# A change to a kernel

A Trainium2 kernel in raw Bass. Each change is traced through the code before it is run; then its result is given, and at the end why.

## The inputs

The reference program's inputs, by name, type and shape:

~~~text
L0_attn_u: float32 [8, 256, 128]
L0_attn_W_in1: float32 [644, 128]
L0_attn_A_log: float32 [4]
L0_attn_conv_w: float32 [384, 384, 4]
L0_attn_conv_b: float32 [384]
L0_attn_prelu_a: float32 []
L0_attn_W_in2: float32 [256, 128]
L0_attn_W_in3: float32 [128, 256]
L0_attn_ln_g: float32 [256]
L0_attn_ln_b: float32 [256]
L0_ffn_wq: float32 [128, 128]
L0_ffn_wk: float32 [128, 128]
L0_ffn_wv: float32 [128, 128]
L0_ffn_wo: float32 [128, 128]
L0_ffn_w_router: float32 [128, 8]
L0_ffn_wg: float32 [8, 128, 384]
L0_ffn_wu: float32 [8, 128, 384]
L0_ffn_wd: float32 [8, 384, 128]
L0_ffn_g1: float32 [128]
L0_ffn_g2: float32 [128]
L0_c: float32 [8, 128]
L0_wmod: float32 [128, 768]
~~~

## The kernel

This version passes the check below. Parts that the changes do not touch are left out, as marked.

~~~python
import concourse.bass as bass
from concourse import mybir
from contextlib import ExitStack
F = mybir.dt.float32
R = mybir.dt.float32r
ALU = mybir.AluOpType
ACT = mybir.ActivationFunctionType
B, L, D = 8, 256, 128
T = L // 128
DI = 2 * D
NS = 64
NH = 4
HP = DI // NH
CH = DI + 2 * NS
CB = CH // 128
KS = 4
AH, AD = 16, 8
NG = 4
NJ = AH // NG
MROW = 3 * AD
E, HID = 8, 384
HB = HID // 128
LN_EPS, RMS_EPS = 1e-5, 1e-6
NEG = -1e30
GA, SBM, CBM, GB = range(4)
DMA = 16
class Signal:
    def __init__(self, sem, per, back=0):
        self.sem, self.per, self.credit = sem, per, per * back
    def at(self, b, n):
        return b * self.per + (self.credit + n)
def apart(eng, parted):
# ... lines 33 to 53 stand in the diff
        CWH = sb("CWH", [128, CB, KS, CH], R)
        CWL = sb("CWL", [128, CB, KS, CH], R)
        in_w = top.enter_context(nc.semaphore("in_w"))
        in_wd = top.enter_context(nc.semaphore("in_wd"))
        P = [top.enter_context(nc.psum_tensor(f"bank{i}", [128, 512], F)) for i in range(8)]
        with ExitStack() as kept:
            def ks(name, shape, dt=F):
                return sb(name, shape, dt, kept)
            HT = ks("HT", [128, B * L])
            U2 = ks("U2", [128, B * T, DI])
# ... lines 64 to 275 stand in the diff
                        last = pe.matmul(P[3][:, m * B:(m + 1) * B], WMOD[:, m * D:(m + 1) * D], SIL[:],
                                         start=True, stop=True)
                    last.then_inc(mod_ps, 1)
                    pe.wait_ge(silb_done, 1)
                    for b in range(B):
                        if b >= 4:
# ... lines 282 to 288 stand in the diff
                        for n in range(4):
                            last = pe.transpose(P[0][:, n * 128:(n + 1) * 128], XN[:, n, :], IDENT)
                        last.then_inc(ht_ps.sem, 1)
                        pe.wait_ge(ht_ev.sem, ht_ev.at(g, 2))
                        pe.wait_ge(dt_ev.sem, dt_ev.at(g - 1, 1))
# ... lines 294 to 296 left out
                        last.then_inc(dt_ps.sem, 1)
                        for n in range(2):
# ... lines 299 to 311 stand in the diff
                def signal(name, per, back=0):
                    return Signal(main.enter_context(nc.semaphore(name)), per, back)
                def start(eng, *signals):
                    for s in signals:
                        eng.sem_inc(s.sem, s.credit)
# ... lines 317 to 383 left out
                PT = ms("PT", [128, NJ, NG, 3 * 128])
# ... lines 385 to 387 left out
                OT = ms("OT", [128, T, D])
# ... lines 389 to 407 left out
                pv_ev = signal("pv_ev", 2, 1)
                ot_ps = signal("ot_ps", 1, 1)
# ... lines 410 to 423 stand in the diff
                            if stage in stages and stage + step in steps:
                                steps[stage + step](r + SHIFT[stage], (odd + SHIFT[stage]) % 2)
                    one(-1, 1, "A")
                    one(0, 0, "AB")
                    with eng.Fori(0, (B - 2) // 2) as i:
                        one(i * 2 + 1, 1, "ABC")
                        one(i * 2 + 2, 0, "ABC")
                    one(B - 1, 1, "BC")
                    one(B, 0, "C")
                QKT, SC, MAXT, PR, PV, OVT, OTT, PROJ = 0, 4, 16, (17, 20, 24, 28), (23, 27, 31), 32, 34, 35
                USES = 36
                def c_bank(n):
                    return P[5 + n % 3]
# ... lines 437 to 461 left out
                def _(pe):
# ... lines 463 to 510 left out
                    def b_seg(b, p):
                        for t in range(T):
# ... lines 513 to 518 stand in the diff
                                      start=True, stop=True).then_inc(seg_ps.sem, 1)
                    def b_st(b, p):
# ... lines 521 to 557 left out
                            last = pe.transpose(P[2][:, t * 128:(t + 1) * 128], HX[p][:, t, :], IDENT)
                        last.then_inc(hxt_ps.sem, 1)
# ... lines 560 to 566 stand in the diff
                        for n in range(4):
# ... lines 568 to 575 left out
                    def c_s(part):
                        def step(b, p):
# ... lines 578 to 580 left out
                            for n in (2 * part, 2 * part + 1):
# ... lines 582 to 585 left out
                                for i, g in enumerate(gs):
                                    rows = slice(32 * j, 32 * j + 32)
# ... lines 588 to 640 left out
                    def c_o(b, p):
# ... lines 642 to 646 left out
                        last.then_inc(ot_ps.sem, 1)
# ... lines 648 to 657 stand in the diff
                                **{f"Cs{i}": c_s(i) for i in range(6)}, "Cm": c_m,
# ... lines 659 to 661 left out
                def _(act):
                    start(act, conv_ev, xt_ev, seg_ev, st_ev, hnt_ev, hxt_ev, qkv_ev, qkt_a, mt_ev, p_ev,
                          ot_ev)
                    def a_x(b, p):
# ... lines 666 to 670 left out
                    def conv(c):
                        def step(b, p):
                            act.wait_ge(conv_ps.sem, conv_ps.at(b, c + 1))
                            act.wait_ge(conv_out.sem, conv_out.at(b - 1, c + 1))
                            nc.scalar.activation(CV[:, c, :], P[(c + 1) % 2][:, 0:L], ACT.Identity,
                                                 bias=CONVB[:, c:c + 1]).then_inc(conv_ev.sem, 1)
                        return step
# ... lines 678 to 745 left out
                    def c_p(j):
                        def step(b, p):
# ... lines 748 to 759 left out
                    def c_pv(u):
                        def step(b, p):
                            act.wait_ge(ov_ps.sem, ov_ps.at(b - 1, 2))
                            last_j = (1, 2, 4)[u]
                            act.wait_ge(pv_ps.sem, pv_ps.at(b, last_j))
                            nc.scalar.activation(OV[:, u:last_j, :].rearrange("p j l -> p (j l)"),
                                                 c_bank(PV[u])[:, 0:(last_j - u) * L], ACT.Copy
                                                 ).then_inc(ov_ev.sem, 1)
                        return step
                    def c_o(b, p):
                        act.wait_ge(ot_ps.sem, ot_ps.at(b, 1))
# ... lines 771 to 777 stand in the diff
                                 **{f"Cpv{u}": c_pv(u) for u in range(3)}, "Co": c_o})
                @block.vector
                def _(dve):
# ... lines 781 to 784 left out
                    nc.vector.memset(XBL[1][:, :, 0:KS - 1].bitcast(F), 0.0).then_inc(zeroed, 1)
                    nc.vector.memset(V9[:, :, :, AD:AD + 1], 1.0)
                    nc.vector.memset(V9[:, :, :, AD + 1:32], 0.0).then_inc(zeroed, 1)
# ... lines 788 to 790 left out
                    nc.vector.memset(PT[:, 0, 0, 0:1], 0.0).then_inc(zeroed, 1)
# ... lines 792 to 795 left out
                    def a_x(b, p):
# ... lines 797 to 801 left out
                    def conv(c):
                        def step(b, p):
                            dve.wait_ge(conv_ev.sem, conv_ev.at(b, c + 1))
                            dve.wait_ge(conv_out.sem, conv_out.at(b, c))
                            nc.vector.tensor_scalar(PM[:], CV[:, c, :], 0.0, PRELU[:, 0:1], ALU.min,
                                                    ALU.mult).then_inc(conv_neg.sem, 1)
                            dve.wait_ge(conv_neg.sem, conv_neg.at(b, c + 1))
                            nc.vector.scalar_tensor_tensor(out=XC[p][:, c, :], in0=CV[:, c, :], scalar=0.0,
                                                           in1=PM[:], op0=ALU.max, op1=ALU.add
                                                           ).then_inc(conv_out.sem, 1)
                        return step
# ... lines 813 to 940 left out
                    def c_ov(b, p):
                        for t in range(T):
# ... lines 943 to 945 left out
                            nc.vector.reciprocal(rec, o[:, :, :, AD]).then_inc(pv_r.sem, 1)
# ... lines 947 to 949 left out
                            nc.vector.tensor_tensor(O[:, t].rearrange("p (g j) d -> p g j d", j=NJ),
                                                    o[:, :, :, 0:AD],
                                                    rec.unsqueeze(3).to_broadcast([128, NG, NJ, AD]),
                                                    ALU.mult).then_inc(pv_ev.sem, 1)
                    def c_o(b, p):
                        dve.wait_ge(wo_ps.sem, wo_ps.at(b, 1))
# ... lines 956 to 962 stand in the diff
                                 "Co": c_o})
# ... lines 964 to 969 stand in the diff
                                G[t][:], TRI.unsqueeze(1).to_broadcast([128, NH, 128]),
                                DA[:, steps_of(b * 2 + t, 1), :].rearrange("p t h -> p (t h)").unsqueeze(2)
                                .to_broadcast([128, NH, 128]), ALU.mult).then_inc(g_done.sem, 1)
                    def b_seg(b, p):
                        pool.wait_ge(cb_ev.sem, cb_ev.at(b, 1))
                        for t in range(T):
                            pool.wait_ge(seg_ev.sem, seg_ev.at(b, t + 1))
                            nc.gpsimd.tensor_tensor(EL[t][:], EL[t][:],
                                                    CBS[:, t, :].unsqueeze(1).to_broadcast([128, NH, 128]),
                                                    ALU.mult).then_inc(m_done.sem, 1)
# ... lines 980 to 986 left out
                    def power(done, ready, n):
                        def step(b, p):
                            pool.wait_ge(ready.sem, ready.at(b, n))
                            nc.gpsimd.tensor_tensor(RSB[:], VEB[:], HALF[:, 0:T], ALU.pow
                                                    ).then_inc(done.sem, 1)
# ... lines 992 to 1000 left out
                        def step(b, p):
                            for at, n in ((0, 2), (L, 3)):
                                pool.wait_ge(p_ev.sem, p_ev.at(b, 3 * j + n))
                                apart(pool, parted)
                                block = PT[:, j, :, at:at + 128]
                                nc.gpsimd.affine_select(out=block, in_=block, compare_op=ALU.is_ge, fill=0.0,
                                                        base=0, pattern=[[0, NG], [1, 128]],
                                                        channel_multiplier=-1).then_inc(p_sel.sem, 1)
# ... lines 1009 to 1029 left out
        with ExitStack() as moe:
# ... lines 1031 to 1080 left out
            def _(sp):
                start(sp, stored)
                with sp.Fori(0, B // 2) as g:
                    sp.wait_ge(res.sem, res.at(g, 3))
                    sp.dma_start(out[:, steps_of(g * 4, 4), :], RES[:]).then_inc(stored.sem, DMA)
                sp.wait_ge(stored.sem, stored.at(B // 2 - 1, DMA))
            @block.gpsimd
            def _(pool):
                for e in range(E):
                    last = nc.gpsimd.memset(RANK[:, e:e + 1], float(E - e))
# ... lines 1091 to 1097 stand in the diff
                    nc.gpsimd.tensor_tensor(WL[1][:, part], RAW[1][:, part], WH[1][:, part].bitcast(F),
                                            ALU.subtract).then_inc(w_lo_up, 1)
# ... lines 1100 to 1102 left out
            def _(act):
                def norm(g):
# ... lines 1105 to 1107 left out
                def turned(g):
                    act.wait_ge(xft_ps.sem, xft_ps.at(g, 1))
                    nc.scalar.activation(XFT[:], P[0][:], ACT.Copy, scale=G2[:, 0:1]).then_inc(xft_ev.sem, 1)
                    act.wait_ge(xft_ev.sem, xft_ev.at(g, 1))
                    nc.scalar.activation(XFH[:], XFT[:], ACT.Copy).then_inc(xf_hi.sem, 1)
# ... lines 1113 to 1137 left out
            def _(dve):
# ... lines 1139 to 1150 left out
                def turned(g):
                    dve.wait_ge(xf_hi.sem, xf_hi.at(g, 1))
                    nc.vector.tensor_tensor(XFL[:], XFT[:], XFH[:].bitcast(F), ALU.subtract
                                            ).then_inc(xf_lo.sem, 1)
# ... lines 1155 to 1234 left out
                for n, part in enumerate(PARTS):
                    dve.wait_ge(w_hi, 2 * n + 1)
                    nc.vector.tensor_tensor(WL[0][:, part], RAW[0][:, part], WH[0][:, part].bitcast(F),
                                            ALU.subtract).then_inc(w_lo_gate, 1)
# ... lines 1239 to 1245 left out
            def _(pe):
                def turned(g):
                    pe.wait_ge(xf_done.sem, xf_done.at(g, 1))
                    for n in range(NQ):
                        last = pe.transpose(P[0][:, n * 128:(n + 1) * 128], XF[:, n, :], IDENT)
                    last.then_inc(xft_ps.sem, 1)
                def logits(g):
# ... lines 1253 to 1259 stand in the diff
                    def down(e):
# ... lines 1261 to 1299 left out
def kernel(**inputs):
# ... lines 1301 to 1304 left out
    def rows(v):
        return np.ascontiguousarray(np.broadcast_to(v.reshape(1, -1), (128, v.size)))
    def cols(v):
        return np.ascontiguousarray(v.reshape(-1, 128).T)
    i = np.arange(128)
    const = np.concatenate([
# ... lines 1311 to 1313 left out
    angle = np.einsum("i,j->ij", np.arange(L, dtype=np.float32), freq)
    angle = np.concatenate([angle, angle], axis=-1)
# ... lines 1316 to 1351 stand in the diff
~~~

## The check

Each version is built for the chip and then run in the instruction-level simulator with its race detector on. The run must end, and the outputs must be finite and agree with the reference within bounds. A version can fail by a data race, a semaphore race, a deadlock, NaN or inf, wrong values, a read of memory that it has not written, or a refusal by the build. The simulator fills memory that was never written with NaN and refuses most reads of bytes that still belong to an earlier tile. The race detector takes semaphore waits and drains, with what follows from them, as order. Queue order serves between TensorE's matmuls and transposes, except in the row-tile case below; on another engine it does not order a compute instruction's write after an earlier compute instruction's read, whatever the distance. It also counts as data races, when nothing orders them, two engines on one PSUM bank and 32-partition quadrant, reads included; two matmuls from different row tiles of one tiling mode into one bank and quadrant; and two Pool instructions in which different Q7 cores both read or both write the same 16 partitions, the cores being counted from each operand's start partition. A wait on an engine's compute instruction covers its earlier compute instructions. Most reads of SBUF or PSUM bytes last written under another tensor's name are refused, padding included.

## Change 1, to the kernel above

~~~diff
--- before.py
+++ after.py
@@ -33,21 +33,36 @@
     eng.sem_inc(parted, 1)
 def steps_of(b, n, size=1):
     return slice(b * size, b * size + n) if isinstance(b, int) else bass.ds(b * size, n)
-def adaln_block(nc, x, cT, wmod, w1T, alog, convw, convb, prelu, w2T, w3T, lng, lnb, wqkv, wo, wr, wg, wu,
-                wd, g1, g2, const, rope, out):
+PACKS = (
+    (("cT", B), ("wmod", 6 * D)),
+    (("const", 640), ("w1T", CH + NH), ("w2T", DI), ("alog", NH), ("convb", CB), ("prelu", 1)),
+    (("lng", 2), ("lnb", 2), ("g1", 1), ("g2", 1), ("wr", E), ("wqkv", 3 * D), ("wo", D), ("w3T", 2 * D),
+     ("rope", 2 * T * AD)),
+)
+def adaln_block(nc, x, packs, convw, wg, wu, wd, out):
     top = ExitStack()
     with top:
         def sb(name, shape, dt=F, ctx=top):
             return ctx.enter_context(nc.sbuf_tensor(name, shape, dt))
         X = sb("X", [128, B * T, D])
         MB = sb("MB", [128, B, 4, D])
-        WR = sb("WR", [128, E])
-        CONST = sb("CONST", [128, 640])
+        def parts(tile, pack):
+            part, at = {}, 0
+            for name, width in pack:
+                part[name] = tile[:, at:at + width]
+                at += width
+            return part
+        PACK = [sb(f"PACK{i}", [128, sum(w for _, w in pack)]) for i, pack in enumerate(PACKS[1:], 1)]
+        part = {**parts(PACK[0], PACKS[1]), **parts(PACK[1], PACKS[2])}
+        CONST, W1, W2, ALOG = (part[n] for n in ("const", "w1T", "w2T", "alog"))
+        CONVB, PRELU, LNG, LNB, G1, G2 = (part[n] for n in ("convb", "prelu", "lng", "lnb", "g1", "g2"))
+        WR, WQKV, WO = (part[n] for n in ("wr", "wqkv", "wo"))
+        W3 = part["w3T"].rearrange("p (c d) -> p c d", c=2)
+        ROPE = part["rope"].rearrange("p (i t d) -> p i t d", i=2, t=T)
         IDENT, UP, TRI = CONST[:, 0:128], CONST[:, 128:256], CONST[:, 256:384]
         MASK = CONST[:, 384:640]
-        HALF = sb("HALF", [128, 4])
+        HALF = sb("HALF", [128, 16])
         H2 = sb("H2", [128, B * T, D])
-        G2 = sb("G2", [128, 1])
         with ExitStack() as after:
             RAW = [sb(f"RAW{i}", [128, E, HID], ctx=after) for i in range(2)]
             WD = sb("WD", [128, E, HB, D], ctx=after)
@@ -64,212 +79,139 @@
             DA = ks("DA", [128, B * T, NH])
             ECS = ks("ECS", [128, B * T, NH])
             EDE = ks("EDE", [128, B * T, NH])
-            W1 = ks("W1", [128, CH + NH])
-            W3 = ks("W3", [128, 2, D])
-            WQKV = ks("WQKV", [128, 3 * D])
-            WO = ks("WO", [128, D])
-            CONVB = ks("CONVB", [128, CB])
-            PRELU = ks("PRELU", [128, 1])
-            LNG = ks("LNG", [128, 2])
-            LNB = ks("LNB", [128, 2])
-            ROPE = ks("ROPE", [128, 2, T, AD])
+            NT = B * T * NH
+            DT = ks("DT", [128, NT])
             with ExitStack() as pre:
                 def ps(name, shape, dt=F):
                     return sb(name, shape, dt, pre)
                 def sem(name):
                     return pre.enter_context(nc.semaphore(name))
                 NGRP = B // 2
-                NT = B * T * NH
-                CT = ps("CT", [128, B])
-                WMOD = ps("WMOD", [128, 6 * D])
+                PACK0 = ps("PACK0", [128, sum(w for _, w in PACKS[0])])
+                part0 = parts(PACK0, PACKS[0])
+                CT, WMOD = part0["cT"], part0["wmod"]
                 SIL = ps("SIL", [128, B])
                 SILB = ps("SILB", [128, B, 128])
                 SA, CA = ps("SA", [128, B]), ps("CA", [128, B])
-                SIGN, MAG = ps("SIGN", [128, B, D]), ps("MAG", [128, B, D])
-                G1 = ps("G1", [128, 1])
-                W2 = ps("W2", [128, DI])
-                ALOG = ps("ALOG", [128, NH])
-                CW = ps("CW", [128, KS, CH])
-                STAT = ps("STAT", [128, 4, 6])
-                MV = ps("MV", [128, 4, 2])
-                VE, RS = ps("VE", [128, 4]), ps("RS", [128, 4])
+                CW = ps("CW", [128, CB, KS, CH])
+                STAT = ps("STAT", [128, B * T, 6])
+                MV = ps("MV", [128, B * T, 2])
+                VE, RS = ps("VE", [128, B * T]), ps("RS", [128, B * T])
                 XN = ps("XN", [128, 4, D])
                 HG = ps("HG", [128, 4, 128])
-                DT, EX, U1, LG, GAP, EQ = (ps(n, [128, NT]) for n in ("DT", "EX", "U1", "LG", "GAP", "EQ"))
-                in_small = sem("in_small")
+                in_pack = [sem(f"in_pack{i}") for i in range(len(PACKS))]
+                in_x = [sem(f"in_x{i}") for i in range(2)]
+                in_conv = [sem(f"in_conv{c}") for c in range(CB)]
                 parted = sem("parted")
-                in_x = sem("in_x")
-                in_conv = sem("in_conv")
                 half_set = sem("half_set")
                 silu_done = sem("silu_done")
                 silb_done = sem("silb_done")
                 mod_ps = sem("mod_ps")
                 mod_ev = sem("mod_ev")
-                mod_fix = sem("mod_fix")
+                mod_col = sem("mod_col")
                 conv_hi = sem("conv_hi")
-                conv_lo = sem("conv_lo")
-                norm = Signal(sem("norm"), 3)
-                root = Signal(sem("root"), 1)
+                stats = sem("stats")
+                root = sem("root")
                 xn_done = Signal(sem("xn_done"), 1)
-                ht_ps = Signal(sem("ht_ps"), 1, 1)
+                ht_ps = Signal(sem("ht_ps"), 1)
                 ht_ev = Signal(sem("ht_ev"), 2, 1)
                 ht_copy = Signal(sem("ht_copy"), 1, 1)
                 dt_ps = Signal(sem("dt_ps"), 1)
                 dt_ev = Signal(sem("dt_ev"), 1, 1)
                 u2_ps = Signal(sem("u2_ps"), 2, 1)
                 u2_ev = Signal(sem("u2_ev"), 2, 1)
-                dt_fix = sem("dt_fix")
-                dt_act = sem("dt_act")
-                sums_ps = sem("sums_ps")
                 block = pre.enter_context(nc.Block())
-                small = [(CT, cT), (WMOD, wmod), (CONST, const), (W2, w2T), (W1, w1T), (ALOG, alog),
-                         (CONVB, convb), (PRELU, prelu), (LNG, lng), (LNB, lnb), (WQKV, wqkv), (WO, wo),
-                         (WR, wr), (W3, w3T), (G1, g1), (G2, g2), (ROPE, rope)]
                 @block.sync
                 def _(sp):
-                    for dst, src in small:
-                        sp.dma_start(dst[:], src).then_inc(in_small, DMA)
+                    for tile, src, loaded in zip([PACK0, *PACK], packs, in_pack):
+                        sp.dma_start(tile[:], src).then_inc(loaded, DMA)
                     for c in range(CB):
-                        if c:
-                            sp.wait_ge(conv_hi, c)
-                            sp.wait_ge(conv_lo, c)
-                        sp.dma_start(CW[:], convw[c]).then_inc(in_conv, DMA)
+                        sp.dma_start(CW[:, c], convw[c]).then_inc(in_conv[c], DMA)
+                    sp.wait_ge(in_pack[2], DMA)
                 @block.gpsimd
                 def _(pool):
-                    def conv_rest(c):
-                        pool.wait_ge(conv_hi, c + 1)
-                        nc.gpsimd.tensor_tensor(CWL[:, c], CW[:], CWH[:, c].bitcast(F),
-                                                ALU.subtract).then_inc(conv_lo, 1)
                     nc.gpsimd.memset(HALF[:], -0.5).then_inc(half_set, 1)
                     pool.wait_ge(half_set, 1)
-                    conv_rest(0)
+                    pool.wait_ge(stats, 3)
+                    nc.gpsimd.tensor_tensor(RS[:], VE[:], HALF[:], ALU.pow).then_inc(root, 1)
+                    for c in range(CB):
+                        pool.wait_ge(conv_hi, c + 1)
+                        nc.gpsimd.tensor_tensor(CWL[:, c], CW[:, c], CWH[:, c].bitcast(F), ALU.subtract)
+                    pool.sem_inc(ht_copy.sem, ht_copy.credit)
                     with pool.Fori(0, NGRP) as g:
-                        pool.wait_ge(norm.sem, norm.at(g, 3))
-                        nc.gpsimd.tensor_tensor(RS[:], VE[:], HALF[:], ALU.pow).then_inc(root.sem, 1)
-                    conv_rest(1)
-                    conv_rest(2)
+                        pool.wait_ge(ht_ev.sem, ht_ev.at(g, 2))
+                        apart(pool, parted)
+                        nc.gpsimd.tensor_copy(HT[:, steps_of(g, 512, 512)],
+                                              HG[:].rearrange("p t d -> p (t d)")).then_inc(ht_copy.sem, 1)
                 @block.scalar
                 def _(act):
-                    act.dma_start(X[:, 0:8, :], x[:, 0:8, :]).then_inc(in_x, DMA)
-                    act.dma_start(X[:, 8:16, :], x[:, 8:16, :]).then_inc(in_x, DMA)
-                    act.sem_inc(ht_ev.sem, ht_ev.credit)
+                    for i in range(2):
+                        act.dma_start(X[:, 8 * i:8 * i + 8, :], x[:, 8 * i:8 * i + 8, :]
+                                      ).then_inc(in_x[i], DMA)
                     act.sem_inc(u2_ev.sem, u2_ev.credit)
-                    act.wait_ge(in_small, len(small) * DMA)
-                    nc.scalar.activation(SIL[:], CT[:], ACT.Silu).then_inc(silu_done, 1)
+                    act.wait_ge(in_pack[0], DMA)
+                    nc.scalar.activation(SIL[:], CT, ACT.Silu).then_inc(silu_done, 1)
                     for b in range(B):
                         act.wait_ge(mod_ps, b + 2)
                         nc.scalar.activation(MB[:, b].rearrange("p m d -> p (m d)"), P[4 + b % 4][:],
                                              ACT.Copy).then_inc(mod_ev, 1)
-                    act.wait_ge(mod_fix, 2)
+                    for c in range(CB):
+                        act.wait_ge(in_conv[c], DMA)
+                        nc.scalar.activation(CWH[:, c], CW[:, c], ACT.Copy).then_inc(conv_hi, 1)
                     with act.Fori(0, NGRP) as g:
-                        act.wait_ge(ht_ps.sem, ht_ps.at(g, 1))
-                        act.wait_ge(u2_ps.sem, u2_ps.at(g - 1, 2))
-                        act.wait_ge(ht_copy.sem, ht_copy.at(g - 1, 1))
-                        for n in range(2):
-                            nc.scalar.activation(
-                                HG[:, 2 * n:2 * n + 2, :].rearrange("p t d -> p (t d)"),
-                                P[0][:, n * 256:(n + 1) * 256], ACT.Identity,
-                                bias=SA[:, steps_of(g * 2 + n, 1)],
-                                scale=CA[:, steps_of(g * 2 + n, 1)]).then_inc(ht_ev.sem, 1)
                         for n in range(2):
                             act.wait_ge(u2_ps.sem, u2_ps.at(g, n + 1))
                             nc.scalar.activation(U2[:, steps_of(g * 4 + 2 * n, 2), :],
                                                  P[1 + n][:].rearrange("p (t d) -> p t d", t=2),
                                                  ACT.Gelu).then_inc(u2_ev.sem, 1)
-                    nc.scalar.activation(ALOG[:], ALOG[:], ACT.Exp).then_inc(dt_act, 1)
-                    act.wait_ge(dt_fix, 1)
-                    nc.scalar.activation(EX[:], U1[:], ACT.Exp).then_inc(dt_act, 1)
-                    act.wait_ge(dt_fix, 2)
-                    nc.scalar.activation(LG[:], U1[:], ACT.Ln).then_inc(dt_act, 1)
-                    act.wait_ge(sums_ps, 1)
-                    nc.scalar.activation(ECS[:].rearrange("p t h -> p (t h)"), P[4][:, 0:NT], ACT.Exp)
-                    nc.scalar.activation(EDE[:].rearrange("p t h -> p (t h)"), P[4][:, NT:2 * NT], ACT.Exp)
                 @block.vector
                 def _(dve):
-                    def conv_high(c):
-                        dve.wait_ge(in_conv, DMA * (c + 1))
-                        nc.vector.tensor_copy(CWH[:, c], CW[:]).then_inc(conv_hi, 1)
-                    dve.sem_inc(ht_copy.sem, ht_copy.credit)
-                    dve.sem_inc(dt_ev.sem, dt_ev.credit)
+                    def normed(g):
+                        for n in range(4):
+                            at = steps_of(g * 4 + n, 1)
+                            last = nc.vector.tensor_scalar(XN[:, n, :], X[:, at, :], MV[:, at, 0],
+                                                           RS[:, at], ALU.subtract, ALU.mult)
+                        last.then_inc(xn_done.sem, 1)
+                    def turned(g, more):
+                        dve.wait_ge(ht_ps.sem, ht_ps.at(g, 1))
+                        dve.wait_ge(u2_ps.sem, u2_ps.at(g - 1, 2))
+                        dve.wait_ge(ht_copy.sem, ht_copy.at(g - 1, 1))
+                        for n in range(2):
+                            nc.vector.tensor_scalar(
+                                HG[:, 2 * n:2 * n + 2, :].rearrange("p t d -> p (t d)"),
+                                P[0][:, n * 256:(n + 1) * 256], CA[:, steps_of(g * 2 + n, 1)],
+                                SA[:, steps_of(g * 2 + n, 1)], ALU.mult, ALU.add).then_inc(ht_ev.sem, 1)
+                        if more:
+                            normed(g + 1)
+                        dve.wait_ge(dt_ps.sem, dt_ps.at(g, 1))
+                        nc.vector.tensor_copy(DT[:, steps_of(g, 16, 16)], P[3][:, 0:16]
+                                              ).then_inc(dt_ev.sem, 1)
+                    for s in (ht_ev, dt_ev):
+                        dve.sem_inc(s.sem, s.credit)
                     dve.wait_ge(silu_done, 1)
                     nc.vector.tensor_copy(SILB[:], SIL[:].unsqueeze(2).to_broadcast([128, B, 128])
                                           ).then_inc(silb_done, 1)
                     dve.wait_ge(mod_ps, 1)
-                    nc.vector.tensor_copy(SA[:], P[3][:, 0:B]).then_inc(mod_fix, 1)
-                    nc.vector.tensor_scalar(CA[:], P[3][:, B:2 * B], 1.0, None, ALU.add).then_inc(mod_fix, 1)
-                    dve.wait_ge(in_x, 2 * DMA)
-                    conv_high(0)
-                    with dve.Fori(0, NGRP) as g:
-                        for n in range(4):
-                            last = nc.vector.bn_stats(STAT[:, n, :], X[:, steps_of(g * 4 + n, 1), :])
-                        last.then_inc(norm.sem, 1)
-                        dve.wait_ge(norm.sem, norm.at(g, 1))
-                        apart(dve, parted)
-                        for n in range(4):
-                            last = nc.vector.bn_aggr(MV[:, n, :], STAT[:, n, :])
-                        last.then_inc(norm.sem, 1)
-                        dve.wait_ge(norm.sem, norm.at(g, 2))
-                        nc.vector.tensor_scalar(VE[:], MV[:, :, 1], LN_EPS, None, ALU.add
-                                                ).then_inc(norm.sem, 1)
-                        dve.wait_ge(root.sem, root.at(g, 1))
-                        dve.wait_ge(ht_ps.sem, ht_ps.at(g - 1, 1))
-                        for n in range(4):
-                            last = nc.vector.tensor_scalar(XN[:, n, :], X[:, steps_of(g * 4 + n, 1), :],
-                                                           MV[:, n, 0:1], RS[:, n:n + 1], ALU.subtract,
-                                                           ALU.mult)
-                        last.then_inc(xn_done.sem, 1)
-                        dve.wait_ge(ht_ev.sem, ht_ev.at(g, 2))
-                        nc.vector.tensor_copy(HT[:, steps_of(g, 512, 512)],
-                                              HG[:].rearrange("p t d -> p (t d)")).then_inc(ht_copy.sem, 1)
-                        dve.wait_ge(dt_ps.sem, dt_ps.at(g, 1))
-                        nc.vector.tensor_copy(DT[:, steps_of(g, 16, 16)], P[3][:, 0:16]
-                                              ).then_inc(dt_ev.sem, 1)
-                    dve.wait_ge(dt_ev.sem, dt_ev.at(NGRP - 1, 1))
-                    nc.vector.tensor_scalar(U1[:], DT[:], 20.0, None, ALU.min).then_inc(dt_fix, 1)
-                    dve.wait_ge(dt_act, 2)
-                    nc.vector.tensor_scalar(U1[:], EX[:], 1.0, None, ALU.add).then_inc(dt_fix, 1)
-                    dve.wait_ge(dt_fix, 2)
-                    nc.vector.tensor_scalar(GAP[:], U1[:], -1.0, None, ALU.add).then_inc(dt_fix, 1)
-                    dve.wait_ge(dt_fix, 3)
-                    nc.vector.tensor_scalar(EQ[:], GAP[:], 0.0, None, ALU.is_equal)
-                    nc.vector.tensor_scalar(GAP[:], GAP[:], 1e-30, None, ALU.max).then_inc(dt_fix, 1)
-                    dve.wait_ge(dt_fix, 4)
-                    nc.vector.reciprocal(GAP[:], GAP[:])
-                    nc.vector.tensor_tensor(EQ[:], EQ[:], EX[:], ALU.mult).then_inc(dt_fix, 1)
-                    dve.wait_ge(dt_fix, 5)
-                    nc.vector.tensor_tensor(GAP[:], GAP[:], EX[:], ALU.mult).then_inc(dt_fix, 1)
-                    dve.wait_ge(dt_fix, 6)
-                    dve.wait_ge(dt_act, 3)
-                    nc.vector.tensor_tensor(LG[:], LG[:], GAP[:], ALU.mult).then_inc(dt_fix, 1)
-                    dve.wait_ge(dt_fix, 7)
-                    nc.vector.tensor_tensor(LG[:], LG[:], EQ[:], ALU.add).then_inc(dt_fix, 1)
-                    dve.wait_ge(dt_fix, 8)
-                    nc.vector.tensor_tensor(LG[:], LG[:], DT[:], ALU.max).then_inc(dt_fix, 1)
-                    dve.wait_ge(dt_fix, 9)
-                    nc.vector.scalar_tensor_tensor(
-                        out=DA[:], in0=LG[:].rearrange("p (t h) -> p t h", h=NH), scalar=-1.0,
-                        in1=ALOG[:].unsqueeze(1).to_broadcast([128, B * T, NH]), op0=ALU.mult,
-                        op1=ALU.mult).then_inc(dt_fix, 1)
-                    conv_high(1)
-                    conv_high(2)
-                    dve.wait_ge(mod_ev, B)
-                    for i, m in enumerate((GA, GB)):
-                        nc.vector.tensor_scalar(SIGN[:], MB[:, :, m, :], 0.0, 2.0, ALU.is_ge, ALU.mult)
-                        nc.vector.scalar_tensor_tensor(out=MAG[:], in0=MB[:, :, m, :], scalar=-1.0,
-                                                       in1=MB[:, :, m, :], op0=ALU.mult, op1=ALU.max
-                                                       ).then_inc(mod_fix, 1)
-                        dve.wait_ge(mod_fix, 3 + 3 * i)
-                        nc.vector.tensor_scalar(MAG[:], MAG[:], 0.25, None, ALU.max).then_inc(mod_fix, 1)
-                        dve.wait_ge(mod_fix, 4 + 3 * i)
-                        nc.vector.scalar_tensor_tensor(out=MB[:, :, m, :], in0=SIGN[:], scalar=-1.0,
-                                                       in1=MAG[:], op0=ALU.add, op1=ALU.mult
-                                                       ).then_inc(mod_fix, 1)
-                        dve.wait_ge(mod_fix, 5 + 3 * i)
-                    nc.vector.tensor_scalar(MB[:, :, CBM, :], MB[:, :, CBM, :], 1.0, None, ALU.add)
-                    nc.vector.tensor_scalar(WQKV[:], WQKV[:], G1[:, 0:1], None, ALU.mult)
+                    nc.vector.tensor_copy(SA[:], P[3][:, 0:B]).then_inc(mod_col, 1)
+                    nc.vector.tensor_scalar(CA[:], P[3][:, B:2 * B], 1.0, None, ALU.add).then_inc(mod_col, 1)
+                    dve.wait_ge(in_x[0], DMA)
+                    dve.wait_ge(in_x[1], DMA)
+                    for n in range(B * T):
+                        last = nc.vector.bn_stats(STAT[:, n, :], X[:, n, :])
+                    last.then_inc(stats, 1)
+                    dve.wait_ge(stats, 1)
+                    for n in range(B * T):
+                        last = nc.vector.bn_aggr(MV[:, n, :], STAT[:, n, :])
+                    last.then_inc(stats, 1)
+                    dve.wait_ge(stats, 2)
+                    nc.vector.tensor_scalar(VE[:], MV[:, :, 1], LN_EPS, None, ALU.add).then_inc(stats, 1)
+                    dve.wait_ge(root, 1)
+                    normed(0)
+                    with dve.Fori(0, NGRP - 1) as g:
+                        turned(g, True)
+                    turned(NGRP - 1, False)
                 @block.tensor
                 def _(pe):
-                    pe.sem_inc(ht_ps.sem, ht_ps.credit)
                     pe.sem_inc(u2_ps.sem, u2_ps.credit)
                     pe.wait_ge(silu_done, 1)
                     for m in range(2):
@@ -282,7 +224,8 @@
                             pe.wait_ge(mod_ev, b - 3)
                         pe.matmul(P[4 + b % 4][:], SILB[:, b, :], WMOD[:, 2 * D:6 * D], start=True,
                                   stop=True).then_inc(mod_ps, 1)
-                    pe.wait_ge(mod_fix, 2)
+                    pe.wait_ge(mod_col, 2)
+                    pe.wait_ge(in_pack[1], DMA)
                     with pe.Fori(0, NGRP) as g:
                         pe.wait_ge(xn_done.sem, xn_done.at(g, 1))
                         pe.wait_ge(ht_ev.sem, ht_ev.at(g - 1, 2))
@@ -299,13 +242,8 @@
                             pe.wait_ge(u2_ev.sem, u2_ev.at(g - 1, n + 1))
                             for t in range(2):
                                 last = pe.matmul(P[1 + n][:, t * DI:(t + 1) * DI], HG[:, 2 * n + t, :],
-                                                 W2[:], start=True, stop=True)
+                                                 W2, start=True, stop=True)
                             last.then_inc(u2_ps.sem, 1)
-                    pe.wait_ge(dt_fix, 10)
-                    pe.wait_ge(mod_ev, B)
-                    dA = DA[:].rearrange("p t h -> p (t h)")
-                    pe.matmul(P[4][:, 0:NT], TRI, dA, start=True, stop=True)
-                    pe.matmul(P[4][:, NT:2 * NT], UP, dA, start=True, stop=True).then_inc(sums_ps, 1)
             with ExitStack() as main:
                 def ms(name, shape, dt=F):
                     return sb(name, shape, dt, main)
@@ -410,14 +348,25 @@
                 ot_ev = signal("ot_ev", 1, 1)
                 wo_ps = signal("wo_ps", 1, 1)
                 h2_done = signal("h2_done", 1, 1)
+                scratch = PT[:].rearrange("p j g l -> p (j g l)")
+                U1, EX, LG, GAP, EQ = (scratch[:, i * NT:(i + 1) * NT] for i in range(5))
+                SIGN, MAG = (scratch[:, 1024 * (1 + i):1024 * (2 + i)].rearrange("p (b d) -> p b d", b=B)
+                             for i in range(2))
+                dt_fix = main.enter_context(nc.semaphore("dt_fix"))
+                dt_act = main.enter_context(nc.semaphore("dt_act"))
+                sums_ps = main.enter_context(nc.semaphore("sums_ps"))
+                sums_ev = main.enter_context(nc.semaphore("sums_ev"))
+                mod_fix = main.enter_context(nc.semaphore("mod_fix"))
                 parted = main.enter_context(nc.semaphore("parted_m"))
                 zeroed = main.enter_context(nc.semaphore("zeroed"))
                 block = main.enter_context(nc.Block())
                 ORDER = [(step[0], step[1:]) for step in (
-                    "Ax Cqkt Bxt Bcb Aconv00 Bseg Cs0 Aconv01 Cs1 Bst By Cs2 Aconv02 Bhv Aout0 Cs3 "
-                    "Aconv10 Cs4 Bhn Cs5 Aconv11 Cm Bw3 Aconv12 Aout1 Cp0 Cp1 Cpv0 Bhxt Cp2 Cpv1 Bqkv "
+                    "Ax Adt Cqkt Bxt Bcb Aconv00 Bseg Cs0 Aconv01 Cs1 Bst By Cs2 Aconv02 Bhv Aout0 Cs3 "
+                    "Aconv10 Cs4 Bhn Cs5 Aconv11 Cm Bw3 Aconv12 Aout1 Asums Amod Cp0 Cp1 Cpv0 Bhxt Cp2 Cpv1 Bqkv "
                     "Cp3 Cpv2 Bv Brope Aconv20 Cov Bsplit Aconv21 Co Aconv22 Ag Aout2").split()]
                 SHIFT = {"A": 1, "B": 0, "C": -1}
+                def only_first(step):
+                    return lambda b, p: step() if isinstance(b, int) and b == 0 else None
                 def rounds(eng, steps):
                     def one(r, odd, stages):
                         for stage, step in ORDER:
@@ -513,6 +462,8 @@
                             pe.wait_ge(g_done.sem, g_done.at(b, t + 1))
                             if t == 0:
                                 pe.wait_ge(qkv_ev.sem, qkv_ev.at(b - 1, 4))
+                                if isinstance(b, int) and b == 0:
+                                    pe.wait_ge(sums_ev, 2)
                             else:
                                 pe.wait_ge(xt_ev.sem, xt_ev.at(b, 1))
                             pe.matmul(P[4 if t == 0 else 2][:], UP, G[t][:].rearrange("p h l -> p (h l)"),
@@ -560,7 +511,7 @@
                     def b_qkv(b, p):
                         pe.wait_ge(hxt_ev.sem, hxt_ev.at(b, 1))
                         for t in range(T):
-                            pe.matmul(P[3 + t][:, 0:3 * D], HXT[:, t, :], WQKV[:], start=True, stop=True
+                            pe.matmul(P[3 + t][:, 0:3 * D], HXT[:, t, :], WQKV, start=True, stop=True
                                       ).then_inc(qkv_ps.sem, 1)
                     def c_qkt(b, p):
                         pe.wait_ge(qk_lo.sem, qk_lo.at(b, 2))
@@ -648,10 +599,16 @@
                         pe.wait_ge(ot_ev.sem, ot_ev.at(b, 1))
                         pe.wait_ge(*freed(b, PROJ))
                         for t in range(T):
-                            last = pe.matmul(c_bank(PROJ)[:, t * D:(t + 1) * D], OT[:, t, :], WO[:],
+                            last = pe.matmul(c_bank(PROJ)[:, t * D:(t + 1) * D], OT[:, t, :], WO,
                                              start=True, stop=True)
                         last.then_inc(wo_ps.sem, 1)
-                    rounds(pe, {"Ax": a_x, **{f"Aconv{c}{ci}": conv(c, ci) for c in range(CB)
+                    def a_sums():
+                        pe.wait_ge(dt_fix, 10)
+                        dA = DA[:].rearrange("p t h -> p (t h)")
+                        pe.matmul(P[4][:, 0:NT], TRI, dA, start=True, stop=True)
+                        pe.matmul(P[4][:, NT:2 * NT], UP, dA, start=True, stop=True).then_inc(sums_ps, 1)
+                    rounds(pe, {"Ax": a_x, "Asums": only_first(a_sums),
+                                **{f"Aconv{c}{ci}": conv(c, ci) for c in range(CB)
                                               for ci in range(CB)},
                                 "Bxt": b_xt, "Bcb": b_cb, "Bseg": b_seg, "Bst": b_st, "By": b_y,
                                 "Bhn": b_hn, "Bw3": b_w3, "Bhxt": b_hxt, "Bqkv": b_qkv, "Cqkt": c_qkt,
@@ -771,7 +728,19 @@
                         act.wait_ge(wo_ps.sem, wo_ps.at(b - 1, 1))
                         nc.scalar.activation(OT[:].rearrange("p t d -> p (t d)"), c_bank(OTT)[:, 0:T * D],
                                              ACT.Copy).then_inc(ot_ev.sem, 1)
-                    rounds(act, {"Ax": a_x, **{f"Aconv{c}2": conv(c) for c in range(CB)},
+                    def a_dt():
+                        nc.scalar.activation(ALOG, ALOG, ACT.Exp).then_inc(dt_act, 1)
+                        act.wait_ge(dt_fix, 1)
+                        nc.scalar.activation(EX, U1, ACT.Exp).then_inc(dt_act, 1)
+                        act.wait_ge(dt_fix, 2)
+                        nc.scalar.activation(LG, U1, ACT.Ln).then_inc(dt_act, 1)
+                    def a_sums():
+                        act.wait_ge(sums_ps, 1)
+                        for i, e in enumerate((ECS, EDE)):
+                            nc.scalar.activation(e[:].rearrange("p t h -> p (t h)"),
+                                                 P[4][:, i * NT:(i + 1) * NT], ACT.Exp).then_inc(sums_ev, 1)
+                    rounds(act, {"Ax": a_x, "Adt": only_first(a_dt), "Asums": only_first(a_sums),
+                                 **{f"Aconv{c}2": conv(c) for c in range(CB)},
                                  "Bxt": b_xt, "Bseg": b_seg, "Bst": b_st, "Bhn": b_hn, "Bhxt": b_hxt,
                                  "Bqkv": b_qkv, "Bv": b_v, "Bsplit": b_split, "Cqkt": c_qkt, "Cm": c_m,
                                  **{f"Cp{j}": c_p(j) for j in range(NJ)},
@@ -956,7 +925,49 @@
                         nc.vector.tensor_tensor(H2[:, steps_of(b * 2, 2), :],
                                                 c_bank(PROJ)[:, 0:T * D].rearrange("p (t d) -> p t d", t=T),
                                                 HX[p][:], ALU.add).then_inc(h2_done.sem, 1)
-                    rounds(dve, {"Ax": a_x, **{f"Aout{c}": conv(c) for c in range(CB)},
+                    def a_dt():
+                        nc.vector.tensor_scalar(U1, DT[:], 20.0, None, ALU.min).then_inc(dt_fix, 1)
+                        dve.wait_ge(dt_act, 2)
+                        nc.vector.tensor_scalar(U1, EX, 1.0, None, ALU.add).then_inc(dt_fix, 1)
+                        dve.wait_ge(dt_fix, 2)
+                        nc.vector.tensor_scalar(GAP, U1, -1.0, None, ALU.add).then_inc(dt_fix, 1)
+                        dve.wait_ge(dt_fix, 3)
+                        nc.vector.tensor_scalar(EQ, GAP, 0.0, None, ALU.is_equal)
+                        nc.vector.tensor_scalar(GAP, GAP, 1e-30, None, ALU.max).then_inc(dt_fix, 1)
+                        dve.wait_ge(dt_fix, 4)
+                        nc.vector.reciprocal(GAP, GAP)
+                        nc.vector.tensor_tensor(EQ, EQ, EX, ALU.mult).then_inc(dt_fix, 1)
+                        dve.wait_ge(dt_fix, 5)
+                        nc.vector.tensor_tensor(GAP, GAP, EX, ALU.mult).then_inc(dt_fix, 1)
+                        dve.wait_ge(dt_fix, 6)
+                        dve.wait_ge(dt_act, 3)
+                        nc.vector.tensor_tensor(LG, LG, GAP, ALU.mult).then_inc(dt_fix, 1)
+                        dve.wait_ge(dt_fix, 7)
+                        nc.vector.tensor_tensor(LG, LG, EQ, ALU.add).then_inc(dt_fix, 1)
+                        dve.wait_ge(dt_fix, 8)
+                        nc.vector.tensor_tensor(LG, LG, DT[:], ALU.max).then_inc(dt_fix, 1)
+                        dve.wait_ge(dt_fix, 9)
+                        nc.vector.scalar_tensor_tensor(
+                            out=DA[:], in0=LG.rearrange("p (t h) -> p t h", h=NH), scalar=-1.0,
+                            in1=ALOG.unsqueeze(1).to_broadcast([128, B * T, NH]), op0=ALU.mult,
+                            op1=ALU.mult).then_inc(dt_fix, 1)
+                        nc.vector.tensor_scalar(WQKV, WQKV, G1, None, ALU.mult).then_inc(mod_fix, 1)
+                    def a_mod():
+                        for i, m in enumerate((GA, GB)):
+                            nc.vector.tensor_scalar(SIGN, MB[:, :, m, :], 0.0, 2.0, ALU.is_ge, ALU.mult)
+                            nc.vector.scalar_tensor_tensor(out=MAG, in0=MB[:, :, m, :], scalar=-1.0,
+                                                           in1=MB[:, :, m, :], op0=ALU.mult, op1=ALU.max
+                                                           ).then_inc(mod_fix, 1)
+                            dve.wait_ge(mod_fix, 2 + 3 * i)
+                            nc.vector.tensor_scalar(MAG, MAG, 0.25, None, ALU.max).then_inc(mod_fix, 1)
+                            dve.wait_ge(mod_fix, 3 + 3 * i)
+                            nc.vector.scalar_tensor_tensor(out=MB[:, :, m, :], in0=SIGN, scalar=-1.0,
+                                                           in1=MAG, op0=ALU.add, op1=ALU.mult
+                                                           ).then_inc(mod_fix, 1)
+                            dve.wait_ge(mod_fix, 4 + 3 * i)
+                        nc.vector.tensor_scalar(MB[:, :, CBM, :], MB[:, :, CBM, :], 1.0, None, ALU.add)
+                    rounds(dve, {"Ax": a_x, "Adt": only_first(a_dt), "Amod": only_first(a_mod),
+                                 **{f"Aout{c}": conv(c) for c in range(CB)},
                                  "Bcb": b_cb, "By": b_y, "Bhv": b_hv, "Bhn": b_hn, "Bw3": b_w3, "Bhxt": b_hxt,
                                  "Brope": b_rope, "Cqkt": c_qkt,
                                  **{f"Cs{i}": c_s(i) for i in range(6)}, "Cm": c_m, "Cov": c_ov,
@@ -964,6 +975,8 @@
                 @block.gpsimd
                 def _(pool):
                     def a_g(b, p):
+                        if isinstance(b, int) and b == 0:
+                            pool.wait_ge(dt_fix, 10)
                         for t in range(T):
                             pool.wait_ge(seg_ps.sem, seg_ps.at(b - 1, t + 1))
                             nc.gpsimd.tensor_tensor(
@@ -1091,7 +1104,7 @@
                 last.then_inc(ranks, 1)
                 def norm(g):
                     pool.wait_ge(ve.sem, ve.at(g, 1))
-                    nc.gpsimd.tensor_tensor(RM4[:], VE4[:], HALF[:], ALU.pow).then_inc(root_m.sem, 1)
+                    nc.gpsimd.tensor_tensor(RM4[:], VE4[:], HALF[:, 0:NQ], ALU.pow).then_inc(root_m.sem, 1)
                 norm(0)
                 for n, part in enumerate(PARTS):
                     pool.wait_ge(w_hi, 2 * n + 2)
@@ -1253,7 +1266,7 @@
                     pe.wait_ge(xft_ev.sem, xft_ev.at(g, 1))
                     pe.wait_ge(route.sem, route.at(g - 1, 18))
                     for n in range(NQ):
-                        last = pe.matmul(P[1][:, n * E:(n + 1) * E], XFT[:, n * 128:(n + 1) * 128], WR[:],
+                        last = pe.matmul(P[1][:, n * E:(n + 1) * E], XFT[:, n * 128:(n + 1) * 128], WR,
                                          start=True, stop=True)
                     last.then_inc(lg_ps.sem, 1)
                 def experts(g, more, split=False):
@@ -1316,36 +1329,41 @@
     sign = np.where(np.arange(AD) < AD // 2, -1.0, 1.0).astype(np.float32)
     rope = np.stack([np.cos(angle), np.sin(angle) * sign]).astype(np.float32)
     w1 = a["L0_attn_W_in1"]
+    small = {
+        "cT": a["L0_c"].T,
+        "wmod": a["L0_wmod"],
+        "const": const,
+        "w1T": w1[DI:].T,
+        "w2T": a["L0_attn_W_in2"].T,
+        "alog": rows(a["L0_attn_A_log"]),
+        "convb": cols(a["L0_attn_conv_b"]),
+        "prelu": rows(a["L0_attn_prelu_a"]),
+        "lng": cols(a["L0_attn_ln_g"]),
+        "lnb": cols(a["L0_attn_ln_b"]),
+        "g1": cols(a["L0_ffn_g1"]),
+        "g2": cols(a["L0_ffn_g2"]),
+        "wr": a["L0_ffn_w_router"],
+        "wqkv": np.concatenate([a["L0_ffn_wq"], a["L0_ffn_wk"], a["L0_ffn_wv"]], axis=1),
+        "wo": a["L0_ffn_wo"],
+        "w3T": a["L0_attn_W_in3"].T.reshape(2, 128, D).transpose(1, 0, 2).reshape(128, 2 * D),
+        "rope": rope.reshape(2, T, 128, AD).transpose(2, 0, 1, 3).reshape(128, 2 * T * AD),
+    }
     data = {
         "x": a["L0_attn_u"].reshape(B * T, 128, D).transpose(1, 0, 2),
-        "cT": a["L0_c"].T,
-        "wmod": a["L0_wmod"],
-        "w1T": w1[DI:].T,
-        "alog": rows(a["L0_attn_A_log"]),
         "convw": a["L0_attn_conv_w"].transpose(1, 2, 0).reshape(CB, 128, KS, CH),
-        "convb": cols(a["L0_attn_conv_b"]),
-        "prelu": rows(a["L0_attn_prelu_a"]),
-        "w2T": a["L0_attn_W_in2"].T,
-        "w3T": a["L0_attn_W_in3"].T.reshape(2, 128, D).transpose(1, 0, 2),
-        "lng": cols(a["L0_attn_ln_g"]),
-        "lnb": cols(a["L0_attn_ln_b"]),
-        "wqkv": np.concatenate([a["L0_ffn_wq"], a["L0_ffn_wk"], a["L0_ffn_wv"]], axis=1),
-        "wo": a["L0_ffn_wo"],
-        "wr": a["L0_ffn_w_router"],
         "wg": a["L0_ffn_wg"].transpose(1, 0, 2),
         "wu": a["L0_ffn_wu"].transpose(1, 0, 2),
         "wd": a["L0_ffn_wd"].reshape(E, HB, 128, D).transpose(2, 0, 1, 3),
-        "g1": cols(a["L0_ffn_g1"]),
-        "g2": cols(a["L0_ffn_g2"]),
-        "const": const,
-        "rope": rope.reshape(2, T, 128, AD).transpose(2, 0, 1, 3),
     }
+    for i, pack in enumerate(PACKS):
+        data[f"pack{i}"] = np.concatenate([small[name] for name, _ in pack], axis=1)
     data = {k: np.ascontiguousarray(v) for k, v in data.items()}
     nc = bacc.Bacc("TRN2", target_bir_lowering=False, num_devices=1)
     args = {k: nc.dram_tensor(f"in_{k}", v.shape, mybir.dt.float32, kind="ExternalInput").ap()
             for k, v in data.items()}
     out = nc.dram_tensor("out_0", (128, B * T, D), mybir.dt.float32, kind="ExternalOutput").ap()
-    adaln_block(nc, **args, out=out)
+    adaln_block(nc, args["x"], [args[f"pack{i}"] for i in range(len(PACKS))], args["convw"], args["wg"],
+                args["wu"], args["wd"], out)
     r = run(nc, [{f"in_{k}": v for k, v in data.items()}], core_ids=[0])
     got = r.results[0]["out_0"]
     return np.ascontiguousarray(got.transpose(1, 0, 2)).reshape(B, L, D)
~~~

### Trace

1. Hunks, in order.
- Top: `PACKS`; PACK1 and PACK2 are top-level tiles, and CONST, W1, W2, ALOG, CONVB, PRELU, LNG, LNB, G1, G2, WR, WQKV, WO, W3 and ROPE become views of them. HALF grows to 16 columns.
- Pre block: DT moves to `kept`; PACK0 holds CT and WMOD; CW becomes [128, CB, KS, CH]. New semaphores are in_pack[3], in_x[2], in_conv[CB], mod_col, stats and root; ht_ps loses its credit. Conv high moves to ScalarE, the HG write to VectorE, the HT copy to Pool, and the statistics are hoisted out of the loop.
- PE pre: waits mod_col 2 and in_pack[1].
- PE pre tail: the sums matmuls and the `mod_ev, B` wait are removed.
- Main: scratch views of PT; five semaphores; steps Adt, Asums, Amod; `only_first`.
- b_seg waits sums_ev 2. WQKV and WO lose `[:]`. `a_sums` on PE writes P[4].
- ScalarE gains `a_dt` and `a_sums`; VectorE gains `a_dt` and `a_mod`; Pool `a_g` waits dt_fix 10.
- MoE: `HALF[:, 0:NQ]`, WR. Host: packing.

2. Shapes. DI = 256, CH = 384, CB = 3, KS = 4. The old pre block converted three conv blocks, which matches CB. PACK1 is 640+388+256+4+3+1 = 1292 columns. PACK2 is 2+2+1+1+8+384+128+256+32 = 814 columns. PACK0 is 776 columns. CW grows from 6144 B to 18432 B while SIGN and MAG (8192 B) leave. At top level W2 adds about 1 KiB and DT adds 256 B in `kept`. The main allocations are left out, so no total can be formed. PT holds 4·4·384 = 6144 columns; the scratch views use 0:320, 1024:2048 and 2048:3072, all disjoint and in range.

3. DMA semaphores. Each DMA has its own semaphore, waited at 16. ScalarE waits in_pack[0] before Silu; PE follows silu_done, which covers WMOD. PE waits in_pack[1] before IDENT, W1 and W2. SP waits in_pack[2], and nothing in the pre block reads PACK2. ScalarE waits `in_conv[c]`, and Pool follows `conv_hi, c + 1`.

4. Statistics chain. stats reaches 1, 2, 3 with a wait between each stage. Pool waits 3, writes RS and increments root. VectorE waits root 1, then runs `normed(0)`. VE, RS and HALF are all [128, 16].

5. Is the SA and CA write ordered before the read in `turned(0)`, now on the same engine? The wait `stats, 1` is on a later VectorE instruction and covers earlier ones. PE's dt matmul into P[3] follows `mod_col, 2`. Both are ordered.

6. XN write after read. For g = 0, PE waits xn_done 1, transposes and sets ht_ps to 1. VectorE waits `ht_ps.at(0, 1)` = 1 before `normed(1)`. For g = 2 the wait is 3, then `normed(3)`. For g = 3 the wait is 4 and there is no further write. Successive XN writes are separated through PE's wait on xn_done and VectorE's wait on ht_ps.

7. P[0] and HG. ht_ev has per 2 and credit 2. PE waits `at(g-1, 2)` = 2g+2, so g = 0 is met by the credit and g = 1 needs 4, both HG writes of group 0. Pool waits `at(g, 2)` = 2g+4. VectorE rewrites HG after `u2_ps.at(g-1, 2)` = 2g+2 and `ht_copy.at(g-1, 1)` = g+1. The dt matmul of g-1 precedes the u2 matmuls on PE, and the Trainium skill's page "PSUM — Partial Sum Buffer" states that matmuls start and complete in program order. The dt matmul's operands (lines 294 to 296) are left out.

8. Can the ht_copy credit be confused with a later increment? Pool posts the credit after the CWL work. VectorE's g = 0 wait (≥ 1) precedes the HG writes, which precede Pool's first copy, so only the credit can meet it. For g = 1 the wait is ≥ 2, and the second copy needs ht_ev 6, which comes after that wait. No cycle forms: conv_hi comes from ScalarE after the eight MB copies, which need mod_ps 9, and PE issues those before its loop.

9. Pool-to-Pool rule. RS, the three CWL writes and the HT copies all start at partition 0 with 128 partitions, so each core keeps its own 16. The CWL writes carry no semaphore. The last `CWL` result in the old code also had no waiter, only the block end. PSUM in pre: VectorE uses P[0] and P[3]; ScalarE uses P[1], P[2] and P[4..7]. No bank is shared between them.

10. Main `a_dt`. It runs in `one(-1, 1, "A")`, where b = 0 is an int; later int rounds give b = 1 for stage A, so it runs once. VectorE writes U1 (dt_fix 1). ScalarE reads U1 into EX (dt_act 2). VectorE rewrites U1 after dt_act 2, and Ln waits dt_fix 2. The body matches the old chain, reaching dt_fix 10.

11. The added neighbour: the VectorE prologue has `nc.vector.memset(PT[:, 0, 0, 0:1], 0.0).then_inc(zeroed, 1)`. That is scratch column 0, which is `U1[:, 0]`. The first write of `a_dt`, `tensor_scalar(U1, DT[:], 20.0, ...)`, hits the same bytes on the same engine and has no wait of its own. Does anything order the two writes? Between them stand lines 792 to 795 and VectorE's `a_x`, lines 797 to 801, all left out. The printed lines show neither a `dve.wait_ge(zeroed, ...)` nor its absence. A wait in `a_x(0)` on a ScalarE or PE result closes the question if that producer had waited, itself or through another engine, on a zeroed count that takes in this memset. The check states queue order as sufficient only between TensorE instructions. This stays open.

12. Same-engine write after read inside `a_dt`. `EQ` reads GAP, then `max` rewrites GAP with no wait between them. `reciprocal(GAP, GAP)` follows a wait on dt_fix 4. The pair is printed unchanged from the passing version, which disagrees with the stated rule unless this pair, whose second instruction rewrites GAP in place, is tolerated here. It therefore cannot be the new fault. In `a_mod`, the second pass's first SIGN and MAG writes follow the first pass's `mod_fix, 4 + 3*i`. The counts are WQKV = 1, then 2, 3, 4, then 5, 6, 7, matching the waits.

13. P[4]. `a_sums` on PE waits dt_fix 10; ScalarE reads after sums_ps 1; b_seg(0) with t = 0 waits sums_ev 2. The lines of the stage-B steps before Bseg (Bxt, Bcb) are left out; conv uses P[0] and P[1]. Readers of ECS and EDE in round 0 are ordered where they follow seg_ps, which follows sums_ev 2; those lines are left out.

14. Unwaited writes. The `MB[:, :, CBM, :]` add has no increment, and mod_fix has no cross-engine waiter. Aout2(0) waits `conv_out.at(0, 2)`, which is Aout1, before Amod. Its `conv_neg` wait, however, is on a VectorE instruction after Amod, so it covers MB. PE reads WQKV after hxt_ev, downstream of later VectorE work. ScalarE's `c_p` overwrites PT in round 1, long after chains through VectorE. G1 is a [128, 1] view, legal as a pointer scalar.

15. Weighing. The pre block closes on printed lines, and the main-block chains close or rest on unchanged waits. The one unclosed place is step 11: two VectorE writes to PT column 0 with no printed wait between them. The memset carries a zeroed increment, but no printed line makes VectorE observe it before `a_dt`, which is the second step of the first round. The forecast is a data race there, with a pass the next most likely result if the omitted prologue waits on zeroed.

Verdict before the run: it fails with a data race (chance of passing: 45 in 100).

### Result

The version passed the check.

## Why change 1 passed

A near version failed with a semaphore race:

~~~text
SemaphoreRace: Activation (I-97) waits for semaphore $102 in_pack >= 16, which can be met by SP (I-52) (incremented it to 16) and also by SP (I-54) (incremented it to 48): on hardware the wait may pass after either.
~~~

From that version to this one:

~~~diff
--- before.py
+++ after.py
@@ -100,7 +100,7 @@
                 XN = ps("XN", [128, 4, D])
                 HG = ps("HG", [128, 4, 128])
-                in_pack = sem("in_pack")
+                in_pack = [sem(f"in_pack{i}") for i in range(len(PACKS))]
                 in_x = [sem(f"in_x{i}") for i in range(2)]
-                in_conv = sem("in_conv")
+                in_conv = [sem(f"in_conv{c}") for c in range(CB)]
                 parted = sem("parted")
                 half_set = sem("half_set")
@@ -124,9 +124,9 @@
                 @block.sync
                 def _(sp):
-                    for tile, src in zip([PACK0, *PACK], packs):
-                        sp.dma_start(tile[:], src).then_inc(in_pack, DMA)
-                    sp.dma_start(CW[:, 0], convw[0]).then_inc(in_conv, DMA)
-                    for c in range(1, CB):
-                        sp.dma_start(CW[:, c], convw[c]).then_inc(in_conv, DMA)
+                    for tile, src, loaded in zip([PACK0, *PACK], packs, in_pack):
+                        sp.dma_start(tile[:], src).then_inc(loaded, DMA)
+                    for c in range(CB):
+                        sp.dma_start(CW[:, c], convw[c]).then_inc(in_conv[c], DMA)
+                    sp.wait_ge(in_pack[2], DMA)
                 @block.gpsimd
                 def _(pool):
@@ -150,5 +150,5 @@
                                       ).then_inc(in_x[i], DMA)
                     act.sem_inc(u2_ev.sem, u2_ev.credit)
-                    act.wait_ge(in_pack, DMA)
+                    act.wait_ge(in_pack[0], DMA)
                     nc.scalar.activation(SIL[:], CT, ACT.Silu).then_inc(silu_done, 1)
                     for b in range(B):
@@ -157,5 +157,5 @@
                                              ACT.Copy).then_inc(mod_ev, 1)
                     for c in range(CB):
-                        act.wait_ge(in_conv, DMA * (c + 1))
+                        act.wait_ge(in_conv[c], DMA)
                         nc.scalar.activation(CWH[:, c], CW[:, c], ACT.Copy).then_inc(conv_hi, 1)
                     with act.Fori(0, NGRP) as g:
@@ -226,5 +226,5 @@
                                   stop=True).then_inc(mod_ps, 1)
                     pe.wait_ge(mod_col, 2)
-                    pe.wait_ge(in_pack, 2 * DMA)
+                    pe.wait_ge(in_pack[1], DMA)
                     with pe.Fori(0, NGRP) as g:
                         pe.wait_ge(xn_done.sem, xn_done.at(g, 1))
~~~

The riskiest part is the load phase. SP issues three pack loads and three `convw` loads back to back, and each consumer needs a different one. It holds because `in_pack` and `in_conv` are lists: every load has its own semaphore, waited at the full `DMA` = 16, as in `act.wait_ge(in_pack[0], DMA)`, `pe.wait_ge(in_pack[1], DMA)` and `act.wait_ge(in_conv[c], DMA)`. `sp.wait_ge(in_pack[2], DMA)` gives the third pack its only printed waiter.

The near version shared one `in_pack`. I-97 is `act.wait_ge(in_pack, DMA)`; I-52 and I-54 are likely the first and third pack loads (16 and 48). Increments of the later loads could help fill the count to 16 and meet the wait with `PACK0` incomplete. The rule comes from the Trainium skill, "DMA: Bandwidth & Descriptors": completion is not FIFO per issuing engine, and DMAs in flight on one semaphore fill each other's count. The message agrees. The waits `in_pack, 2 * DMA` and, for `c` below 2, `in_conv, DMA * (c + 1)` have the same shape, though the message does not name them.

The kernel before the change also shared semaphores. `in_small` was waited only at `len(small) * DMA`, and each later `convw` load followed the waits on `conv_hi` and `conv_lo`, so one was in flight at a time. The pass is the simulator's; the chip is not run.

The trace in hindsight. Step 15 went wrong. Step 11 says "The check states queue order as sufficient only between TensorE instructions", and that holds for the memset of `PT[:, 0, 0, 0:1]` and the write of `U1`, which are two writes; it rightly left the question open. Step 15 turned "no printed wait between them" into a race, although step 11 had noted that VectorE's `a_x` stands between and is left out. Step 12 had found an unwaited same-engine pair on `GAP` in the passing kernel, but that is a read and an in-place overwrite, not two writes, and says nothing of the pair in step 11. What orders the two writes is not printed, and no race was reported.

Step 2 is false on "At top level W2 adds about 1 KiB": the packs hold 2106 columns against 649 (`CONST`, `WR`, `G2`), so 5828 B more per partition stay live through the MoE block, plus 48 B of `HALF`. Step 3 closed the real risk correctly.

To carry over. When a change puts several loads in flight and consumers wait for them separately, check that each wait is on a semaphore that only that load increments, or is at the total of all loads sharing it, or that every increment it does not count is ordered after the wait or after the increments it counts. An unprinted wait between two same-engine writes leaves the question open and does not by itself forecast a race.
